# A change to a kernel

A Trainium2 kernel in Tile. Each change is traced through the code before it is run; then its result is given, and at the end why.

## The inputs

The reference program's inputs, by name, type and shape:

~~~text
x: float32 [4, 56, 56, 96]
L0_conv_norm_w: float32 [96]
L0_conv_norm_b: float32 [96]
L0_conv_in_w: float32 [384, 96]
L0_conv_out_w: float32 [96, 192]
L0_conv_ssm_dtw: float32 [4, 192, 12]
L0_conv_ssm_dtb: float32 [4, 192]
L0_conv_ssm_xw: float32 [4, 44, 192]
L0_conv_ssm_Alog: float32 [4, 192, 16]
L0_conv_ssm_D: float32 [4, 192]
L0_conv_dir_w: float32 [4]
L0_conv_norm2_w: float32 [96]
L0_conv_norm2_b: float32 [96]
L0_conv_ffn_w1: float32 [384, 96]
L0_conv_ffn_b1: float32 [384]
L0_conv_ffn_w2: float32 [96, 384]
L0_conv_ffn_b2: float32 [96]
L1_conv_dw_w: float32 [96, 1, 3, 3]
L1_conv_dw_b: float32 [96]
L1_conv_bn1_g: float32 [96]
L1_conv_bn1_b: float32 [96]
L1_conv_bn1_m: float32 [96]
L1_conv_bn1_v: float32 [96]
L1_conv_pw_w: float32 [96, 96]
L1_conv_pw_b: float32 [96]
L1_conv_bn2_g: float32 [96]
L1_conv_bn2_b: float32 [96]
L1_conv_bn2_m: float32 [96]
L1_conv_bn2_v: float32 [96]
L1_conv_ln_g: float32 [96]
L1_conv_ln_b: float32 [96]
L1_conv_in_proj_w: float32 [384, 96]
L1_conv_conv_w: float32 [192, 1, 3, 3]
L1_conv_conv_b: float32 [192]
L1_conv_x_proj_w: float32 [4, 38, 192]
L1_conv_dt_w: float32 [4, 192, 6]
L1_conv_dt_b: float32 [4, 192]
L1_conv_A_logs: float32 [768, 16]
L1_conv_Ds: float32 [768]
L1_conv_out_norm_g: float32 [192]
L1_conv_out_norm_b: float32 [192]
L1_conv_out_proj_w: float32 [96, 192]
L1_conv_fus_w: float32 [96, 192]
L1_conv_fus_b: float32 [96]
L1_conv_fus_ln_g: float32 [96]
L1_conv_fus_ln_b: float32 [96]
L2_attn_Wqkv: float32 [96, 288]
L2_attn_bqkv: float32 [288]
L2_attn_Wff: float32 [96, 96]
L2_attn_bff: float32 [96]
L2_ffn_W1: float32 [384, 96]
L2_ffn_b1: float32 [384]
L2_ffn_W2: float32 [96, 384]
L2_ffn_b2: float32 [96]
L3_attn_Wqkv: float32 [96, 288]
L3_attn_bqkv: float32 [288]
L3_attn_Wff: float32 [96, 96]
L3_attn_bff: float32 [96]
L3_ffn_W1: float32 [384, 96]
L3_ffn_b1: float32 [384]
L3_ffn_W2: float32 [96, 384]
L3_ffn_b2: float32 [96]
~~~

## The kernel

This version passes the check below. Parts that the changes do not touch are left out, as marked.

~~~python
from contextlib import ExitStack
from itertools import chain, cycle
import numpy as np
import concourse.bass as bass
import concourse.tile as tile
from concourse import mybir
from concourse._compat import with_exitstack
from concourse.masks import make_identity
F32 = mybir.dt.float32
F16 = mybir.dt.float16
BF16 = mybir.dt.bfloat16
F8 = mybir.dt.float8e5
AF = mybir.ActivationFunctionType
ALU = mybir.AluOpType
AX = mybir.AxisListType
NB = 4
HS = 56
L = HS * HS
C = 96
DI = 192
NS = 16
NE = 2
NG = 3
NQ = 4
NT = 112
CW = 448
CR = CW // HS
NCW = L // CW
CS = 448
ROW = CS + 2
WIDE = NG * ROW + 2
INNER = slice(2, CS + 2)
NCS = L // CS
RANK = (12, 6)
NW, LATE_NW = 13, 20
NWIN = 5
OWN = ()
OWN_TAIL = ()
SPARE = (0.9, 2.4)
ACT_LIMIT, PE_LIMIT = 4.0, 7.0
BANKS, LATE_BANKS = 2, 4
DEPTH, LATE_DEPTH = 3, 6
WARM, PER_P = 6.8, 1.6
ORDER = (((0, 0), (0, 1), (1, 0), (1, 1)), ((0, 1), (1, 0), (1, 1), (0, 0)))
WD = NE * 128 + NE * C + NE + NE * NQ * NG
EXP_AND_LN = 6
class Cols:
    def __init__(self, rows):
        self.rows, self.parts, self.at, self.n = rows, [], {}, 0
    def add(self, name, a):
        a = np.asarray(a)
        a = a.reshape(a.shape[0], -1)
        if a.shape[0] < self.rows:
            a = np.concatenate([a, np.zeros((self.rows - a.shape[0], a.shape[1]), a.dtype)], 0)
        self.at[name] = (self.n, a.shape[1])
        self.parts.append(a)
        self.n += a.shape[1]
    def array(self):
        return np.ascontiguousarray(np.concatenate(self.parts, 1))
def _in_blocks(w):
    u, z = w[..., :DI], w[..., DI:]
    return np.concatenate([u[..., :128], z[..., :128], u[..., 128:], z[..., 128:]], -1)
def lay_out(i):
    i = {k: np.asarray(v) for k, v in i.items()}
    c96, c128, w96, w128, q96, q128 = Cols(C), Cols(128), Cols(C), Cols(128), Cols(C), Cols(128)
    p0, p1 = "L0_conv_", "L1_conv_"
    for n in ("norm_w", "norm_b", "norm2_w", "norm2_b", "ffn_b2"):
        c96.add("0" + n, i[p0 + n][:, None])
    for n in (
        "dw_b bn1_g bn1_b bn1_m bn1_v pw_b bn2_g bn2_b bn2_m bn2_v ln_g ln_b fus_b fus_ln_g fus_ln_b"
    ).split():
        c96.add("1" + n, i[p1 + n][:, None])
    by_row = lambda w: w.reshape(-1, 32, 3, 3).transpose(2, 1, 0, 3).reshape(C, -1)
    c96.add("1conv_w", by_row(np.concatenate([np.reshape(i[p1 + n], (-1, 9)) for n in ("conv_w", "dw_w")])))
    for l in "23":
        c96.add(l + "bq", i[f"L{l}_attn_bqkv"][:C, None])
# ... lines 77 to 79 left out
    scan = (
        (i[p0 + "ssm_xw"], i[p0 + "ssm_dtw"], i[p0 + "ssm_dtb"], i[p0 + "ssm_Alog"], i[p0 + "ssm_D"]),
        (
            i[p1 + "x_proj_w"],
            i[p1 + "dt_w"],
            i[p1 + "dt_b"],
            i[p1 + "A_logs"].reshape(4, DI, NS),
            i[p1 + "Ds"].reshape(4, DI),
        ),
    )
    wd = np.zeros((2, 4, 128, WD), np.float32)
    for l, (xw, dw, db, al, dd) in enumerate(scan):
        r = RANK[l]
        for k in range(4):
# ... lines 94 to 100 left out
            wt[32 : 32 + r] = dw[k].T
            bias = np.zeros((128, NE), np.float32)
            bias[:C] = db[k].reshape(NE, C).T
            a = al[k].reshape(NE, NG, 32, 4, NQ).transpose(2, 3, 0, 4, 1).reshape(128, -1)
            wd[l, k] = np.concatenate([m.reshape(128, -1), wt, bias, a], 1)
        c128.add(f"{l}D", dd.T.reshape(NE, C, 4).swapaxes(0, 1))
    c128.add("0dir", np.broadcast_to(i[p0 + "dir_w"], (128, 4)))
    c128.add("0b1", i[p0 + "ffn_b1"].reshape(3, 128).T)
    for n, v in (
        ("1conv_b", i[p1 + "conv_b"][:, None]),
        ("1g", i[p1 + "out_norm_g"][:, None]),
        ("1b", i[p1 + "out_norm_b"][:, None]),
    ):
        c128.add(n + "a", v[:128])
        c128.add(n + "b", v[128:])
    w96.add("0in", _in_blocks(i[p0 + "in_w"].T))
    w96.add("1in", _in_blocks(i[p1 + "in_proj_w"].T))
    w96.add("0w1", i[p0 + "ffn_w1"].T)
    w96.add("1pw", i[p1 + "pw_w"])
    f = i[p1 + "fus_w"].T
    w96.add("1fa", f[:C])
    w96.add("1fb", f[C:])
    w96.add("1out", i[p1 + "out_proj_w"])
    w = i[p0 + "out_w"].T
    w128.add("0outa", w[:128])
# ... lines 126 to 137 left out
class Net:
    def __init__(self, ctx, tc, aps, at, out):
        self.tc, self.nc, self.aps, self.at, self.out = tc, tc.nc, aps, at, out
        pool = lambda name, **kw: ctx.enter_context(tc.tile_pool(name=name, **kw))
        self.const = pool("const", bufs=1)
# ... lines 143 to 145 left out
        self.nw, self.nwin, self.depth, self.banks, self.ring = NW, NWIN, DEPTH, BANKS, None
        self.tables = False
        self.both = self.big.tile([C, NE, L], F32, name="U")
        self.U = [self.both[:, e] for e in range(NE)]
        self.Y = [self.big.tile([C, L], F32, name=f"Y{e}") for e in range(NE)]
        self.wp = pool("work", bufs=2)
        self.setup()
        self.dg = None
# ... lines 154 to 159 left out
        d = lambda name, *shape: [self.dram.tile(list(shape), F32, name=f"{name}{i}") for i in range(NB)]
# ... lines 161 to 164 left out
    def open_scans(self):
        self.scan_pool = ExitStack()
        self.sp = self.scan_pool.enter_context(self.tc.tile_pool(name="scan", bufs=2))
    def late(self):
        self.scan_pool.close()
        self.wp = self.pool("late", bufs=2)
        self.nw, self.nwin, self.depth, self.banks = LATE_NW, LATE_DEPTH + 1, LATE_DEPTH, LATE_BANKS
        tags = (("ps", BANKS), ("da0", 1), ("da1", 1), ("da2", 1), ("pp", 1), ("b", 1), ("y", 1))
        self.ring = cycle([t for t in tags for _ in range(t[1])])
    def ps(self):
        tag, bufs = next(self.ring) if self.ring else ("ps", BANKS)
        return self.psum.tile([128, 512], F32, tag=tag, name=tag, bufs=bufs)
    def w(self, rows=128):
        return self.wp.tile([128, CW], F32, tag="w", name="w", bufs=self.nw)[:rows]
    def par(self, group, name):
        a, n = self.at[group][name]
        return self.tiles[group][:, a : a + n]
    def fold(self, name, w, g=None):
        nc = self.nc
        n = w.shape[1]
        o = self.const.tile([C, n], F32, name=name)
        if g is not None:
            nc.vector.tensor_scalar_mul(o, w, g)
            w = o
        ps = self.ps()
        nc.tensor.matmul(ps[:C, :n], self.avg96, w, start=True, stop=True)
        nc.vector.tensor_tensor(o, w, ps[:C, :n], ALU.subtract)
        return o
    def fold_bias(self, name, w, b, extra=None):
        nc = self.nc
        o = self.const.tile([128, 3], F32, name=name)
        ps = self.ps()
        for m in range(3):
            nc.tensor.matmul(ps[:, m : m + 1], w[:, 128 * m : 128 * m + 128], b, start=True, stop=True)
        if extra is None:
            nc.vector.tensor_copy(o, ps[:, :3])
        else:
            nc.vector.tensor_tensor(o, ps[:, :3], extra, ALU.add)
        return o
    def small(self, name, rows, cols, *terms):
        nc = self.nc
        o = self.const.tile([rows, cols], F32, name=name)
        ps = self.ps()
        for i, (a, b) in enumerate(terms):
            nc.tensor.matmul(ps[:rows, :cols], a, b, start=i == 0, stop=i == len(terms) - 1)
        nc.vector.tensor_copy(o, ps[:rows, :cols])
        return o
    def setup(self):
        nc, tc, const = self.nc, self.tc, self.const
        par = self.par
        self.tiles = {}
        for g in ("c96", "c128", "w128"):
            t = const.tile(list(self.aps[g].shape), F32, name=g)
            nc.scalar.dma_start(t, self.aps[g])
            self.tiles[g] = t
        self.qkv = const.tile([C + 1, 2, 3 * C], F32, name="qkv")
        for n in range(2):
            nc.scalar.dma_start(self.qkv[C : C + 1, n, :], self.aps["bqkv"][n : n + 1, :])
        self.ident = const.tile([128, 128], F32, name="ident")
        make_identity(nc, self.ident)
        self.four = const.tile([128, 32], F32, name="four")
        nc.vector.tensor_reduce(self.four, self.ident.rearrange("p (d s) -> p d s", s=4), AX.X, ALU.add)
        self.three = const.tile([C, 32], F32, name="three")
        nc.vector.tensor_reduce(self.three, self.ident[:C, :C].rearrange("p (y d) -> p d y", y=3), AX.X, ALU.add)
        self.avg96 = const.tile([C, C], F32, name="avg96")
        nc.vector.memset(self.avg96, 1.0 / C)
        self.cen96 = const.tile([C, C], F32, name="cen96")
        nc.vector.tensor_tensor(self.cen96, self.ident[:C, :C], self.avg96, ALU.subtract)
        self.avg192 = const.tile([128, C], F32, name="avg192")
        nc.vector.memset(self.avg192, 1.0 / DI)
        self.neg192 = const.tile([128, 128], F32, name="neg192")
        nc.vector.memset(self.neg192, -1.0 / DI)
        self.cen192 = const.tile([128, 128], F32, name="cen192")
        nc.vector.tensor_tensor(self.cen192, self.ident, self.neg192, ALU.add)
        self.power = const.tile([128, 4], F32, name="power")
        nc.vector.memset(self.power, -0.5)
        self.eps = {}
        for e in (1e-5, 1e-6):
            self.eps[e] = const.tile([128, 1], F32, name=f"eps{int(1e6 * e + 0.5)}")
            nc.vector.memset(self.eps[e], e)
        self.mask = const.tile([C, 6, 16], F32, name="mask")
        nc.gpsimd.memset(self.mask, 16.0**-0.5)
        nc.gpsimd.affine_select(
            out=self.mask, in_=self.mask, compare_op=ALU.is_ge, fill=0.0, base=0,
            pattern=[[-16, 6], [0, 16]], channel_multiplier=1,
        )
        nc.gpsimd.affine_select(
            out=self.mask, in_=self.mask, compare_op=ALU.is_ge, fill=0.0, base=15,
            pattern=[[16, 6], [0, 16]], channel_multiplier=-1,
        )
    def fold_weights(self):
        nc, tc, const = self.nc, self.tc, self.const
        par = self.par
        w = const.tile([128, 4], F32, name="wts")
        m = const.tile([128, 1], F32, name="wmax")
        d = par("c128", "0dir")
        nc.vector.tensor_reduce(m, d, AX.X, ALU.max)
        nc.vector.tensor_scalar(w, d, m, None, ALU.subtract)
        nc.scalar.activation(w, w, AF.Exp)
        nc.vector.tensor_reduce(m, w, AX.X, ALU.add)
        nc.vector.reciprocal(m, m)
        nc.vector.tensor_scalar(w, w, m, None, ALU.mult)
        self.cscale = const.tile([128, 4], F32, name="cscale")
        nc.vector.tensor_reduce(m, self.ident[:, : 2 * NS : 2], AX.X, ALU.add)
        nc.vector.tensor_scalar(self.cscale, w, m, None, ALU.mult)
        nc.vector.tensor_scalar(m, m, -1.0, 1.0, ALU.mult, ALU.add)
        nc.vector.tensor_scalar(self.cscale, self.cscale, m, None, ALU.add)
        self.skip = []
        for l in range(2):
            dv = par("c128", f"{l}D")[:C].rearrange("p (e k) -> p e k", e=NE)
            s = const.tile([C, NE], F32, name=f"dsum{l}")
            if l == 0:
                dw = const.tile([C, NE, 4], F32, name="dw")
                nc.vector.tensor_tensor(dw, dv, w[:C].unsqueeze(1).to_broadcast([C, NE, 4]), ALU.mult)
                dv = dw
            nc.vector.tensor_reduce(s, dv, AX.X, ALU.add)
            g = const.tile([C, NE, C], F32, name=f"skip{l}")
            for e in range(NE):
                nc.vector.tensor_scalar_mul(g[:, e], self.ident[:C, :C], s[:, e : e + 1])
            self.skip.append(g)
        bn = {}
        for n, bias in (("bn1", "1dw_b"), ("bn2", "1pw_b")):
            s = const.tile([C, 1], F32, name=n + "s")
            t = const.tile([C, 1], F32, name=n + "t")
            nc.scalar.activation(s, par("c96", f"1{n}_v"), AF.Sqrt, bias=self.eps[1e-5][:C])
            nc.vector.reciprocal(s, s)
            nc.vector.tensor_tensor(s, s, par("c96", f"1{n}_g"), ALU.mult)
            nc.vector.tensor_tensor(t, par("c96", bias), par("c96", f"1{n}_m"), ALU.subtract)
            nc.vector.tensor_tensor(t, t, s, ALU.mult)
            nc.vector.tensor_tensor(t, t, par("c96", f"1{n}_b"), ALU.add)
            bn[n] = (s, t)
        self.bn1 = bn["bn1"]
        self.w1q = const.tile([C, 2, 3, 128], F8, name="w1q")
        self.w2q = const.tile([128, 2, 3, C], F8, name="w2q")
        self.b1q = const.tile([128, 2, 3], F32, name="b1q")
        self.b2q = const.tile([C, 2], F32, name="b2q")
        with tc.tile_pool(name="stage", bufs=1) as st:
            self.sel = const.tile([128, NQ, 128], BF16, name="sel")
            parts = st.tile([128, 128], F32, name="parts")
            nc.vector.tensor_tensor(parts[:, :32], self.ident[:, 64:96], self.ident[:, 96:], ALU.add)
            nc.vector.tensor_tensor(parts[:, :32], parts[:, :32], self.ident[:, :32], ALU.add)
            for q in range(NQ):
                nc.vector.tensor_copy(
                    self.sel[:, q].rearrange("p (d s) -> p d s", s=4),
                    parts[:, 8 * q + 1 : 8 * q + 8 : 2].unsqueeze(1).to_broadcast([128, 32, 4]),
                )
            self.some = self.upper(self.tiles["w128"][:, :CS])
            self.minus = const.tile([128, 64], BF16, name="minus")
            nc.vector.tensor_scalar(self.minus[64:], self.ident[64:, 64:], -1.0, None, ALU.mult)
            self.zeros = const.tile([128, 2 * HS], BF16, name="zeros")
            nc.vector.memset(self.zeros, 0.0)
            t = st.tile([C, 2, 3, 128], F32, name="q96")
            nc.scalar.dma_start(t.rearrange("p l m f -> p (l m f)"), self.aps["q96"])
            nc.vector.tensor_copy(self.w1q, t, saturate=False)
            t = st.tile([128, 2, 3, C], F32, name="q128")
            nc.scalar.dma_start(t.rearrange("p l m f -> p (l m f)"), self.aps["q128"])
            nc.vector.tensor_copy(self.w2q, t, saturate=False)
            for n, l in enumerate("23"):
                t = st.tile([128, 3], F8, name="b1s")
                nc.vector.tensor_copy(t, par("c128", l + "b1"), saturate=False)
                nc.vector.tensor_copy(self.b1q[:, n, :], t)
                t = st.tile([C, 1], F8, name="b2s")
                nc.vector.tensor_copy(t, par("c96", l + "b2"), saturate=False)
                nc.vector.tensor_copy(self.b2q[:, n : n + 1], t)
            t = st.tile(list(self.aps["w96"].shape), F32, name="w96")
# ... lines 330 to 342 left out
            self.wff = const.tile([C, 2, C], F32, name="wff")
            self.wqt = const.tile([C, 2, C], F32, name="wqt")
            for n, l in enumerate("23"):
                f = st.tile([C, 3 * C], F32, name="qkvf")
                w = par("w96", l + "qkv")
                ps = self.ps()
                nc.tensor.matmul(ps[:C, : 3 * C], self.avg96, w, start=True, stop=True)
                nc.vector.tensor_tensor(self.qkv[:C, n], w, ps[:C, : 3 * C], ALU.subtract)
                ps = self.ps()
                nc.tensor.transpose(ps[:C, :C], self.qkv[:C, n, :C], self.ident[:C, :C])
                nc.vector.tensor_copy(self.wqt[:, n], ps[:C, :C])
                nc.vector.tensor_copy(self.wff[:, n], par("w96", l + "ff"))
            s2, t2 = bn["bn2"]
            t = st.tile([C, C], F32, name="pws")
# ... lines 357 to 362 left out
            for n, s in (("a", slice(0, 128)), ("b", slice(128, DI))):
                rows = s.stop - s.start
                y = self.small("wy" + n, rows, C, (out[:, s], par("w96", "1fb")))
                for l, p in ((self.wyg, "1g"), (self.wyb, "1b")):
                    t = const.tile([rows, C], F32, name="w" + p + n)
                    nc.vector.tensor_scalar_mul(t, y, par("c128", p + n)[:rows])
                    l.append(t)
    def in_order(self, a, orient, lo, n):
        a = a.rearrange("p (h w) -> p w h" if orient else "p (h w) -> p h w", w=HS)
        return a[:, lo // HS : (lo + n) // HS, :]
    def pp(self):
        return self.psum.tile([128, 512], F32, tag="pp", name="pp", bufs=1)[:, :CS]
    def project_step(self, ch, e):
        if e == 0:
            ch.ps = self.pp()
        self.nc.tensor.matmul(
            ch.ps.rearrange("p (a b) -> p a b", b=HS), ch.par.wx[:, e],
            self.in_order(self.U[e], ch.orient, ch.c * CS, CS), start=e == 0, stop=e == NE - 1,
        )
    def parameters(self, ch):
        nc, sp = self.nc, self.sp
        if ch.step == 0:
            self.p = p = Step()
            wd = sp.tile([128, WD], F32, name="wd")
# ... lines 387 to 393 left out
            p.na = sp.tile([128, NE, NQ, NG], F32, name="na")
            p.carry = sp.tile([128, NE, NQ, NG], F32, name="carry")
        ch.par = self.p
    def inputs(self, ch):
        if ch.opening:
            assert ch.c in self.loaded
        elif ch.first:
            assert (ch.l, ch.i) in self.ready
        for n in [ch.c] if ch.opening else range(NCS)[:: -1 if ch.rev else 1] if ch.first else ():
            a = slice(n * CS, (n + 1) * CS)
            for e in range(NE):
                self.nc.sync.dma_start(self.U[e][:, a], self.ud[ch.i][C * e : C * e + C, a])
    def rows(self, ch):
        nc, sp, p = self.nc, self.sp, ch.par
        if ch.step == 0:
            na = p.na.rearrange("p e q g -> p (e q g)")
            nc.scalar.activation(na, p.alog, AF.Exp)
            nc.scalar.mul(na, na, -1.0)
        ch.cf = sp.tile([128, CS], F32, name="cf", bufs=3)
        if ch.l == 0:
            nc.scalar.activation(ch.cf, ch.ps, AF.Copy, scale=self.cscale[:, ch.k : ch.k + 1])
        else:
            nc.scalar.copy(ch.cf, ch.ps)
    def step_size(self, ch, e):
        rows = slice(32, 32 + RANK[ch.l])
        ch.pd = self.pp()[:C]
        self.nc.tensor.matmul(ch.pd, ch.par.wt[rows, C * e : C * e + C], ch.cf[rows], start=True, stop=True)
    def softplus(self, ch, e):
        scalar = self.nc.scalar
        if e == 0:
            ch.dtc = self.shifted(C, NE, "dtc", 1)
        scalar.activation(ch.dtc[:, e], ch.pd, AF.Exp, bias=ch.par.dtb[:, e : e + 1])
        if e == NE - 1:
            scalar.activation(ch.dtc, ch.dtc, AF.Ln, bias=1.0)
    def shifted(self, rows, n, name, bufs=2):
        t = self.sp.tile([rows, 2 + n * CS], F32, name=name, bufs=bufs)
        return t[:, 2:].rearrange("p (n t) -> p n t", t=CS)
    def times_u(self, ch):
        ch.duc = self.sp.tile([C, NE, CS], F32, name="duc", bufs=1)
        u = self.both.rearrange("p e (h w) -> p e w h" if ch.orient else "p e (h w) -> p e h w", w=HS)
        lo = ch.c * CS // HS
        in_rows = lambda t: t.rearrange("p e (a b) -> p e a b", b=HS)
        self.nc.gpsimd.tensor_tensor(in_rows(ch.duc), in_rows(ch.dtc), u[:, :, lo : lo + CS // HS], ALU.mult)
    def park(self, t):
        d = self.dram.tile([NE, 32, NG, CS], F32, tag="dd", name="dd", bufs=6)
        for g in range(NG):
            self.nc.sync.dma_start(d[:, :, g].rearrange("e d t -> d e t"), t[32 * g : 32 * g + 32])
        return d
    def spread(self, t, d):
        rows = d.rearrange("d g t -> d (g t)").unsqueeze(1).to_broadcast([32, 4, NG * CS])
        self.nc.sync.dma_start(t.rearrange("p g t -> p (g t)"), rows)
    def spread_dt(self, ch, e):
        ch.dt.append(self.sp.tile([128, NG, CS], F32, name="dt"))
        self.spread(ch.dt[e], ch.dtd[e])
    def spread_du(self, ch, e):
        ch.du.append(self.shifted(128, NG, "du"))
        self.spread(ch.du[e], ch.dud[e])
    def groups(self, t, at):
        return t[:, at : at + NG * ROW].rearrange("p (g t) -> p g t", t=ROW)
    def fetch(self, ch, q):
        t = self.sp.tile([128, 2, CS], F32, name="cb", bufs=5)
        rows = ch.cd[8 * q : 8 * q + 8].rearrange("(s k) t -> s (k t)", k=2)
        self.nc.sync.dma_start(
            t.rearrange("p k t -> p (k t)"), rows.unsqueeze(0).to_broadcast([32, 4, 2 * CS])
        )
        ch.cb.append(t)
    def prepare(self, ch, o):
        nc = self.nc
        if o == -14:
            self.parameters(ch)
        if o == (-14 if ch.opening else -12):
            self.inputs(ch)
        if o == -9:
            ch.cd = self.dram.tile([2 * NS, CS], F32, tag="cd", name="cd", bufs=3)
# ... lines 468 to 481 left out
    def prepare_on_scalar(self, ch, o):
        if o == -10:
            self.rows(ch)
        elif o in (-9, -8):
            part = slice(64 if o == -9 else 96, 128)
            self.nc.scalar.copy(ch.cf[part], ch.ps[part])
        elif o in (-7, -6):
            self.softplus(ch, o + 7)
    def on_tensor(self, ch, o):
        for e in self.projected(ch, o):
            self.project_step(ch, e)
        if o in (-10, -9):
            self.less(ch, 64 if o == -10 else 96)
        elif o in (-8, -7):
            self.step_size(ch, o + 8)
    def projected(self, ch, o):
        return () if o not in (-12, -11) else (o + 12,) if not ch.first else (0, 1) if o == -11 else ()
    def less(self, ch, at):
        self.nc.tensor.matmul(
            ch.ps[at:], self.minus[at:, at - 64 :], self.upper(ch.cf[at:]), start=False, stop=True, skip_group_check=True
        )
    def spread_b(self, ch, q):
        ps = self.psum.tile([128, 512], F32, tag="b", name="b", bufs=1)[:, :CS]
        self.nc.tensor.matmul(ps, self.sel[:, q], self.upper(ch.cf), start=True, stop=True)
        return ps
    def upper(self, x):
        return x.bitcast(BF16).rearrange("p (t h) -> p t h", h=2)[:, :, 1]
    def scans(self):
        nc, sp = self.nc, self.sp
        chunks = []
        for l in range(2):
            for i in range(NB):
                for n, (orient, rev) in enumerate(ORDER[l]):
                    for step in range(NCS):
                        ch = Step()
                        ch.l, ch.i, ch.orient, ch.rev, ch.step = l, i, orient, rev, step
                        ch.k = 2 * orient + rev if l == 0 else orient + 2 * rev
                        ch.c = NCS - 1 - step if rev else step
                        ch.n, ch.first = n, n == 0 and step == 0
                        ch.skip = n == 0
# ... lines 522 to 526 left out
        per = NE * NQ
        da = [self.psum.tile([128, 512], F32, name=f"da{g}")[:, : CS + 4] for g in range(NG)]
        for t in da:
            nc.vector.memset(t, 0.0)
        def steps(n):
            return [(ch, n - per * j) for j, ch in enumerate(chunks[max(0, n // per) : n // per + 3], max(0, n // per))]
        def ahead(n):
            for ch, o in steps(n):
                self.on_tensor(ch, o)
# ... lines 536 to 545 left out
        def decay(n, g):
            if n < len(rounds):
                ch, e, q = rounds[n]
                nc.scalar.activation(da[g][:, INNER], ch.dt[e][:, g], AF.Exp, scale=ch.par.na[:, e, q, g : g + 1])
        def column(t, at):
            return t[:, at : at + 2 * ROW + 1 : ROW]
        def carried(n):
            if n < len(rounds):
                ch, e, q = rounds[n]
                hs[n] = sp.tile([128, WIDE], F32, name="h", bufs=3)
                if not ch.step:
                    return
                nc.scalar.copy(column(hs[n], ROW if ch.rev else 1), ch.par.carry[:, e, q])
        def kept(n):
            ch, e, q = rounds[n]
            if ch.step < NCS - 1:
                nc.scalar.copy(ch.par.carry[:, e, q], column(hs[n], 2 if ch.rev else CS + 1))
        def own(n):
            ch, e, q = rounds[n]
            return NQ * e + q in (OWN_TAIL if ch.l and ch.i else OWN)
        hs, bs = {}, {}
        def tokens(t):
            return self.groups(t, 2)[:, :, :CS]
        def begin(n):
            if n < len(rounds):
                ch, e, q = rounds[n]
                bs[n] = self.spread_b(ch, q)
                if not own(n):
                    nc.gpsimd.tensor_tensor(tokens(hs[n])[:, 2], ch.du[e][:, 2], ch.cb[q][:, 1], ALU.mult)
        def products(n):
            ch, e, q = rounds[n]
            for g in range(3 if own(n) else 2):
                nc.vector.tensor_tensor(tokens(hs[n])[:, g], ch.du[e][:, g], bs[n], ALU.mult)
        def scan(n, g):
            ch, e, q = rounds[n]
            c = 1 if ch.step else 0
            way = slice(CS + 1 + c, 1, -1) if ch.rev else slice(2 - c, CS + 2)
            h = hs[n][:, g * ROW :]
            nc.vector.tensor_tensor_scan(h[:, way], da[g][:, way], h[:, way], 0.0, ALU.mult, ALU.add)
# ... lines 585 to 587 left out
        self.exp_and_ln()
        self.tables = True
        for g in range(NG):
            decay(0, g)
        late = []
        for n, (ch, e, q) in enumerate(rounds):
# ... lines 594 to 602 left out
            for c, o in steps(n):
                self.prepare_on_scalar(c, o)
            ended = late.pop(0) if len(late) == 2 else None
            if ended:
                self.keep_busy(ended[2])
# ... lines 608 to 623 left out
            hc = sp.tile([128, NG, CS], F32, name="hc", bufs=3)
            nc.gpsimd.tensor_tensor(
                hc, tokens(hs[n]), ch.cb[q][:, 0].unsqueeze(1).to_broadcast([128, NG, CS]), ALU.mult,
            )
            late.append((ch, e, q, hc))
# ... lines 629 to 631 left out
        self.keep_sums(ch, e, q)
        yield "C", len(rounds), 0
    def keep_busy(self, q):
        if q:
            self.add_zeros(int(max(0.0, WARM - self.work) + 0.5))
        self.work = 0.0
    def add_zeros(self, n):
        for _ in range(n):
            self.nc.tensor.matmul(self.y[:C], self.zeros[:, :C], self.some, start=False, stop=False)
    def add_up(self, ch, e, q, hc):
        nc = self.nc
        if q == 0:
            self.y = self.psum.tile([128, 512], F32, tag="y", name="y", bufs=1)[:, :CS]
            o = self.y[:C].rearrange("p (a b) -> p a b", b=HS)
            a, w = (self.U[e], self.skip[ch.l][:, e]) if ch.skip else (self.Y[e], self.ident[:C, :C])
            nc.tensor.matmul(o, w, self.in_order(a, ch.orient, ch.c * CS, CS), start=True, stop=False)
            self.add_zeros(2)
        for n, g in enumerate((0, 1, 2, 2)):
            nc.tensor.matmul(
                self.y[32 * n : 32 * n + 32], self.four, hc[:, g], start=n == 3, stop=n == 3 or q == NQ - 1,
            )
    def keep_sums(self, ch, e, q):
        y = self.in_order(self.Y[e], ch.orient, ch.c * CS, CS)
        self.nc.scalar.copy(y, self.y[:C].rearrange("p (a b) -> p a b", b=HS))
        if ch.n < 3:
            return
        s = slice(ch.c * CS, (ch.c + 1) * CS) if ch.orient == 0 else slice(0, L)
        if ch.orient == 0 or ch.last:
            self.nc.sync.dma_start(self.yd[ch.i][C * e : C * e + C, s], self.Y[e][:, s])
        if e == NE - 1:
            self.kept = (ch.l, ch.i, ch.step + 1)
    def factor(self, *x):
        xc = self.ps()[:C, :CW]
        for n, t in enumerate(x):
            self.nc.tensor.matmul(xc, self.cen96, t, start=n == 0, stop=n == len(x) - 1)
        return xc
    def exp_and_ln(self):
        scalar = self.nc.scalar
        scalar.add_instruction(
            mybir.InstLoadActFuncSet(
                name=self.nc.get_next_instruction_name(), engine=mybir.EngineType.Activation, act_func_set_id=EXP_AND_LN
            )
        )
    def squares(self, xc):
        sq = self.w(xc.shape[0])
        self.nc.scalar.activation(sq, xc, AF.Square)
        return sq
    def spread_factor(self, eps, *terms):
        nc = self.nc
        if self.ring:
            ps, f = self.ps()[:C, :CW], terms[0][0][:C]
            for n, (sq, avg) in enumerate(terms):
                nc.tensor.matmul(ps, avg, sq, start=n == 0, stop=n == len(terms) - 1)
            yield "F1 a1.2"
            nc.scalar.activation(f, ps, AF.Ln, bias=self.eps[eps][:C])
            nc.scalar.activation(f, f, AF.Exp, scale=-0.5)
            yield "C0"
            return f
        ps = self.ps()
        blocks = [slice(q * NT, (q + 1) * NT) for q in range(4)]
        for q, b in enumerate(blocks):
            for n, (sq, avg) in enumerate(terms):
                nc.tensor.matmul(ps[:NT, q : q + 1], sq[:, b], avg[:, :1], start=n == 0, stop=n == len(terms) - 1)
        rs = self.wp.tile([NT, 4], F32, name="rs", bufs=12)
        if not self.tables:
            yield "F0 a.3"
            nc.scalar.activation(rs, ps[:NT, :4], AF.Identity, bias=self.eps[eps][:NT])
            nc.gpsimd.tensor_tensor(rs, rs, self.power[:NT], ALU.pow)
            yield "C1 p2.4"
        else:
            yield "F1 a.6"
            nc.scalar.activation(rs, ps[:NT, :4], AF.Ln, bias=self.eps[eps][:NT])
            nc.scalar.activation(rs, rs, AF.Exp, scale=-0.5)
            yield "C1 p2.4"
        ps = self.ps()[:C, :CW]
        for q, b in enumerate(blocks):
            nc.tensor.matmul(
                ps[:, b], rs[:, q : q + 1].to_broadcast([NT, C]), self.ident[:NT, :NT], start=True, stop=True
            )
        return ps
    def normed(self, eps, x, held, out=None):
        xc = self.factor(x)
        yield "F0 a.5"
        sq = self.squares(xc)
        yield "C1 p1"
        f = yield from self.spread_factor(eps, (sq, self.avg96))
        yield f"C{held}"
        out = self.w(C) if out is None else out
        self.nc.vector.tensor_tensor(out, x, f, ALU.mult)
        return out
    def project(self, l, i, xr, s):
        nc = self.nc
        b = self.in_b[l]
        d = (self.ud, self.md)[l][i]
        yield "C2 p2.6"
        ps = []
        for m in (1, 2):
            ps.append(self.ps()[:, :CW])
            nc.tensor.matmul(ps[-1], self.in_w[l][:, 128 * m : 128 * m + 128], xr, start=True, stop=True)
        yield "F1 a3.8"
        t = [self.w(), self.w()]
        nc.scalar.activation(t[0], ps[0], AF.Silu, bias=b[:, 1:2])
        nc.scalar.activation(t[1][64:], ps[1][64:], AF.Silu, bias=b[64:, 2:3])
        self.exp_and_ln()
        yield "F0 a.6"
        nc.scalar.activation(t[1][:64], ps[1][:64], AF.Identity, bias=b[:64, 2:3])
        yield "C1 p1.3"
        p = self.ps()[:, :CW]
        nc.tensor.matmul(p, self.in_w[l][:, :128], xr, start=True, stop=True)
        yield "F0 a.6"
        nc.sync.dma_start(self.zd[i][:128, s], t[0])
        nc.sync.dma_start(self.zd[i][128:, s], t[1][64:])
        nc.sync.dma_start(d[128:, s], t[1][:64])
        t = self.w()
        nc.scalar.activation(t, p, AF.Identity, bias=b[:, 0:1])
        yield "C0"
        nc.sync.dma_start(d[:128, s], t)
    def get(self, d, rows, s):
        t = self.w(rows)
        self.nc.sync.dma_start(t, d[:, s])
        return t
    def diagonals(self, w):
        t = self.wp.tile([C, 3 * NG, 3, 32], F32, name="dg", bufs=1)
        out = []
        for n in range(w.shape[1] // 3):
            for x in range(3):
                self.nc.gpsimd.tensor_scalar_mul(t[:, n, x], self.three, w[:, 3 * n + x : 3 * n + x + 1])
                yield "F0"
            out.append(t[:, n])
        return out
    def conv(self, diag, parts):
        for n, x in enumerate((1, 0, 2)):
            dx = x - 1
            x0, x1 = max(0, -dx), min(HS, HS - dx)
            for block, win, ps, r0, rows in parts:
                o = ps.rearrange("p (a b) -> p a b", b=HS)
                self.nc.tensor.matmul(
                    o[:, :, x0:x1], diag[block][:, x], win[:, r0 : r0 + rows, x0 + dx : x1 + dx],
                    start=n == 0, stop=n == 2,
                )
    def window(self, d, block, c, n=2):
        t = self.wp.tile([C, 2, CR, HS], F32, name="win", bufs=self.nwin)
        rows = d[32 * block : 32 * block + 32 * n].rearrange("(b r) t -> r b t", r=32)
        for y in range(3):
            a = (c * CR + y) * HS
            self.nc.sync.dma_start(
                t[32 * y : 32 * y + 32, :n].rearrange("p b u v -> p b (u v)"), rows[:, :, a : a + CW]
            )
        return t
    def overlap(self, part, n, depth=9, ready=lambda c: True):
        live, c = [], 0
        while live or c < n:
            if self.slot == "C" and c < n and len(self.live) < min(depth, self.depth) and ready(c):
                live.append([part(c), "C0", 0])
                self.live.append(live[-1])
                c += 1
            chosen = []
            for g in live:
# ... lines 790 to 794 left out
                if place[0] == self.slot and held <= self.banks and self.room(act, pe):
                    self.spend(act, pe)
                    g[2] = new
                    chosen.append((act, len(chosen), g))
            for act, n_, g in sorted(chosen):
                g[1] = next(g[0], None)
# ... lines 801 to 804 left out
    def spend(self, act, pe):
        self.work += PER_P * pe
        self.backlog = [a + b for a, b in zip(self.backlog, (act, pe))]
    def half_round(self):
        self.backlog = [max(0.0, a - b) for a, b in zip(self.backlog, SPARE)]
    def room(self, act, pe):
        a, p = self.backlog
        return not self.paced or (act == 0 or a + act <= ACT_LIMIT) and (pe == 0 or p + pe <= PE_LIMIT)
    def load(self, i):
        nc = self.nc
        def part(c):
            s = slice(c * CW, (c + 1) * CW)
            t = self.w(NT)[:, : 4 * C].rearrange("q (t c) -> q t c", t=4)
            nc.sync.dma_start(t, self.aps["x"][i, s].rearrange("(t q) c -> q t c", q=NT))
            yield "C0"
            yield "C1 p2.6"
            ps = self.ps()[:C, :CW]
            for q in range(4):
                nc.tensor.transpose(ps[:, q * NT : (q + 1) * NT], t[:, q, :], self.ident[:NT, :NT])
            yield "F0 a.5"
            x = self.w(C)
            nc.scalar.copy(x, ps)
            yield "C1 p1.3"
            nc.sync.dma_start(self.xd[i][:, s], x)
            xr = yield from self.normed(1e-6, x, 0)
# ... lines 830 to 837 left out
    def middle(self, i):
# ... lines 839 to 845 left out
        def part(c):
            s = slice(c * CW, (c + 1) * CW)
            d, z = self.yd[i], self.zd[i]
            ya, yb, za, zb = self.get(d[:128], 128, s), self.get(d[128:], 64, s), self.get(z[:128], 128, s), self.get(z[128:], 64, s)
            x = self.get(self.xd[i], C, s)
            yield "C0"
            yield "C0"
            nc.gpsimd.tensor_tensor(ya, ya, za, ALU.mult)
            nc.gpsimd.tensor_tensor(yb, yb, zb, ALU.mult)
            yield "C1 p2.6"
            ps = self.ps()[:C, :CW]
            nc.tensor.matmul(ps, par("w128", "0outa"), ya, start=True, stop=False)
            nc.tensor.matmul(ps, par("w128", "0outb")[:64], yb, start=False, stop=True)
            yield "C1 p1.3"
            nc.vector.tensor_tensor(x, x, ps, ALU.add)
            xr = yield from self.normed(1e-6, x, 1)
            g, ps = [], [self.ps()[:, :CW]]
            nc.tensor.matmul(ps[0], self.w1[:, :128], xr, start=True, stop=True)
            yield "F0 a3.2"
            g.append(self.w())
            nc.scalar.activation(g[0], ps[0], AF.Gelu, bias=self.b1[:, :1])
            self.exp_and_ln()
            yield "C2 p2.6"
            for m in (1, 2):
                ps.append(self.ps()[:, :CW])
                nc.tensor.matmul(ps[m], self.w1[:, m * 128 : (m + 1) * 128], xr, start=True, stop=True)
            yield "F0 a3.8"
            for m in (1, 2):
                g.append(self.w())
                nc.scalar.activation(g[m], ps[m], AF.Gelu, bias=self.b1[:, m : m + 1])
            self.exp_and_ln()
            yield "C1 p3.9"
            ps = self.ps()[:C, :CW]
            for m in range(3):
                nc.tensor.matmul(ps, w2[:, m, :], g[m], start=m == 0, stop=m == 2)
            yield "C1 p1.3"
            nc.vector.scalar_tensor_tensor(x, ps, par("c96", "0ffn_b2"), x, ALU.add, ALU.add)
            nc.sync.dma_start(self.xd[i][:, s], x)
# ... lines 884 to 889 left out
        def convolve(c):
            s = slice(c * CW, (c + 1) * CW)
            wins = [self.window(self.mw[i], n, c) for n in (0, 2)]
            yield "C0"
# ... lines 894 to 896 left out
            win = self.window(self.mw[i], 4, c)
            yield "F0 a3.2"
            t = self.w()
            nc.scalar.activation(t, ps, AF.Silu, bias=par("c128", "1conv_ba"))
            self.exp_and_ln()
            yield "C1 p2"
            ps = self.ps()
            o = [ps[64 * h : 64 * h + 64, : CW // 2] for h in range(2)]
# ... lines 905 to 908 left out
            nc.sync.dma_start(self.ud[i][:128, s], t)
            yield "F0 a3.4"
            t = self.w(64)
            for h in range(2):
                nc.scalar.activation(
                    t[:, h * CW // 2 : (h + 1) * CW // 2], o[h], AF.Silu, bias=par("c128", "1conv_bb")[:64]
                )
            self.exp_and_ln()
# ... lines 917 to 920 left out
    def run(self, part):
        got = []
        def whole(_):
            yield "C1"
            got.append((yield from part))
        yield from self.overlap(whole, 1)
        return got[0]
    def branch(self, i):
        nc = self.nc
        def part(c):
            s = slice(c * CW, (c + 1) * CW)
            z = self.zd[i]
            wins = [self.window(self.xw[i], n, c, min(2, NG - n)) for n in (0, 2)]
# ... lines 934 to 938 left out
            self.conv(self.dg, parts)
            yield "F0 a.7"
            fo = self.w(C)
            nc.scalar.activation(fo, ps, AF.Relu, bias=self.bn1[1], scale=self.bn1[0])
            yield "C1 p3.9"
            ps = self.ps()[:C, :CW]
            nc.tensor.matmul(ps, self.wc, fo, start=True, stop=False)
            nc.tensor.matmul(ps, self.wyb[0], za, start=False, stop=False)
            nc.tensor.matmul(ps, self.wyb[1], zb, start=False, stop=True)
            yield "F0 a.6"
            nc.scalar.activation(fo, ps, AF.Identity, bias=self.bf)
            yield "C0"
            nc.sync.dma_start(self.fd[i][:, s], fo)
        yield from self.overlap(part, NCW, 2)
    def fuse(self, i):
        nc = self.nc
        par = self.par
        def part(c):
            s = slice(c * CW, (c + 1) * CW)
            d, z = self.yd[i], self.zd[i]
            za, zb = self.get(z[:128], 128, s), self.get(z[128:], 64, s)
            ya, yb = self.get(d[:128], 128, s), self.get(d[128:], 64, s)
            yield "C0"
            yield "C1 p2.6"
            pa = self.ps()[:, :CW]
            nc.tensor.matmul(pa, self.cen192, ya, start=True, stop=False)
            nc.tensor.matmul(pa, self.neg192[:64], yb, start=False, stop=True)
            yield "F1 a.5"
            sa = self.squares(pa)
            yield "C1 p2.6"
            nc.vector.tensor_tensor(za, za, pa, ALU.mult)
            pb = self.ps()[:64, :CW]
            nc.tensor.matmul(pb, self.neg192[:, :64], ya, start=True, stop=False)
            nc.tensor.matmul(pb, self.cen192[:64, :64], yb, start=False, stop=True)
            yield "F1 a.5"
            nc.scalar.activation(yb, pb, AF.Square)
            yield "C1 p1.5"
            nc.vector.tensor_tensor(zb, zb, pb, ALU.mult)
            fo = self.get(self.fd[i], C, s)
            f = yield from self.spread_factor(1e-5, (sa, self.avg192), (yb, self.avg192[:64]))
            yield "F0 a.5"
            rs = self.w(C)
            nc.scalar.copy(rs, f)
            yield "C1 p2.6"
            ps = self.ps()[:C, :CW]
            nc.tensor.matmul(ps, self.wyg[0], za, start=True, stop=False)
            nc.tensor.matmul(ps, self.wyg[1], zb, start=False, stop=True)
            yield "C1 p2.6"
            nc.vector.tensor_tensor(rs, rs, ps, ALU.mult)
            xc = self.factor(fo, rs)
            yield "F0 a1.1"
            sq = self.squares(xc)
            nc.scalar.activation(fo, xc, AF.Copy, scale=par("c96", "1fus_ln_g"))
            yield "C1 p1"
            f = yield from self.spread_factor(1e-5, (sq, self.avg96))
            yield "C1"
            nc.vector.tensor_tensor(fo, fo, f, ALU.mult)
            x = self.get(self.xd[i], C, s)
            yield "C0"
            nc.gpsimd.tensor_tensor(x, fo, x, ALU.add)
            yield "F0 a.5"
            nc.scalar.activation(x, x, AF.Identity, bias=par("c96", "1fus_ln_b"))
            yield "C1 p1.3"
            nc.sync.dma_start(self.md[i][:C, s], x)
            yield from self.gram(0, i, c, x, s)
        yield from self.overlap(part, NCW, ready=lambda c: self.kept >= (1, i, c + 1))
    def attend(self, i):
        nc = self.nc
        par = self.par
        for n in range(2):
            wq, bq = yield from self.run(self.attention(n, self.g.pop(i)))
            def ffn(c):
                s = slice(c * CW, (c + 1) * CW)
                d = self.md[i][:C]
                x, xr = self.get(d, C, s), self.get(self.xrd[i], C, s)
                yield "C0"
                yield "C1 p1.3"
                ps = self.ps()[:C, :CW]
                nc.tensor.matmul(ps, wq, xr, start=True, stop=True)
                yield "C1 p1.3"
                nc.vector.scalar_tensor_tensor(x, ps, bq, x, ALU.add, ALU.add)
                xc = self.factor(x)
                yield "F0 a1.1"
                sq = self.squares(xc)
                xs = self.w(C)
                nc.scalar.copy(xs, xc)
                yield "C1 p1"
                f = yield from self.spread_factor(1e-5, (sq, self.avg96))
                yield "C1 p.6"
                xq = self.wp.tile([C, CW], F8, name="xq", bufs=self.depth)
                nc.vector.tensor_tensor(xq, xs, f, ALU.mult, saturate=False)
                hq = self.wp.tile([128, 3, CW], F8, name="hq", bufs=self.depth)
                def relu(m, ps):
                    h = self.wp.tile([128, CW], F16, name="h", bufs=2)
                    if m == 1 and self.ring:
                        nc.vector.tensor_copy(h, ps)
                        nc.vector.tensor_scalar(h, h, self.b1q[:, n, m : m + 1], 0.0, ALU.add, ALU.max)
                        nc.vector.tensor_copy(hq[:, m], h, saturate=False)
                        return
                    nc.scalar.copy(h, ps)
                    nc.scalar.activation(h, h, AF.Relu, bias=self.b1q[:, n, m : m + 1])
                    nc.scalar.activation(hq[:, m], h, AF.Copy, saturate=False)
                ps = self.ps()[:, :CW]
                nc.tensor.matmul(ps, self.w1q[:, n, 0, :], xq, start=True, stop=True)
                yield "F0 a1.7"
                relu(0, ps)
                yield "C2 p1.2"
                ps = []
                for m in (1, 2):
                    ps.append(self.ps()[:, :CW])
                    nc.tensor.matmul(ps[-1], self.w1q[:, n, m, :], xq, start=True, stop=True)
                yield "F0 a3.3"
                for m in (1, 2):
                    relu(m, ps[m - 1])
                yield "C1 p1.5"
                ps = self.ps()[:C, :CW]
                for m in range(3):
                    nc.tensor.matmul(ps, self.w2q[:, n, m, :], hq[:, m], start=m == 0, stop=m == 2)
                yield "F0 a1.1"
                y = self.wp.tile([C, CW], F16, name="yq", bufs=self.depth - 1)
# ... lines 1059 to 1079 left out
    def gram(self, n, i, c, x, s):
        nc = self.nc
        xr = self.wp.tile([C + 1, CW], F32, name="xra", bufs=self.depth)
# ... lines 1083 to 1086 left out
        ps = self.ps()
# ... lines 1088 to 1093 left out
        ps = self.ps()[:m, :m]
# ... lines 1095 to 1098 left out
        if c == 0:
            self.g[i] = self.wp.tile([m, m], F32, name="gram", bufs=3)
# ... lines 1101 to 1103 left out
    def attention(self, n, g):
        nc = self.nc
        m = C + 1
        def step(rows, *terms):
            ps = self.ps()[:rows, :C]
            nc.tensor.matmul(ps, *terms, start=True, stop=True)
            o = self.wp.tile([m, C], F32, tag="at", name="at", bufs=2)[:rows]
            return ps, o
        ps, gv = step(m, g, self.qkv[:, n, 2 * C :])
        yield "C1"
        nc.vector.tensor_copy(gv, ps)
        ps, kv = step(C, gv, self.qkv[:, n, C : 2 * C])
        yield "C1"
        nc.vector.tensor_tensor(kv, ps, self.mask.rearrange("p a b -> p (a b)"), ALU.mult)
        ps, p = step(C, kv, self.wff[:, n])
# ... lines 1119 to 1121 left out
        ps = self.ps()[:C, :1]
        nc.tensor.matmul(ps, p, self.par("c96", l + "bq"), start=True, stop=True)
        yield "C1"
        bq = self.wp.tile([C, 1], F32, name="bq", bufs=2)
        nc.vector.tensor_tensor(bq, ps, self.par("c96", l + "bff"), ALU.add)
        ps, _ = step(C, self.wqt[:, n], p)
        yield "C0"
        wq = self.wp.tile([C, C], F32, name="wq", bufs=2)
# ... lines 1130 to 1134 left out
def tile_net(ctx: ExitStack, tc: tile.TileContext, aps, at, out):
    net = Net(ctx, tc, aps, at, out)
    def go_on(lanes):
        return [lane for lane in lanes if next(lane, lane) is not lane]
    def alone(lanes, until=lambda: False):
        net.slot, net.paced = "C", False
        while lanes and not until():
            lanes = go_on(lanes)
            net.slot = "CF"[net.slot == "C"]
        return lanes
# ... lines 1145 to 1153 left out
    E = mybir.EngineType
# ... lines 1155 to 1168 left out
def kernel(**inputs):
# ... lines 1170 to 1172 left out
    data, at = lay_out(inputs)
    nc = _bacc.Bacc("TRN2", target_bir_lowering=False, num_devices=1, dynamic_dma_scratch_size=4096)
    arrays, aps = {}, {}
    for name, a in data.items():
        arrays[f"in_{name}_dram"] = a
        aps[name] = nc.dram_tensor(
            f"in_{name}_dram", a.shape, mybir.dt.from_np(a.dtype), kind="ExternalInput"
        ).ap()
    out = nc.dram_tensor("out_0_dram", (NB, L, C), mybir.dt.from_np(dtype), kind="ExternalOutput").ap()
# ... lines 1182 to 1186 left out
~~~

## The check

Each version is built for the chip and then run in the instruction-level simulator with its race detector on. The run must end, and the outputs must be finite and agree with the reference within bounds. A version can fail by a data race, a semaphore race, a deadlock, NaN or inf, wrong values, a read of memory that it has not written, or a refusal by the build. The simulator fills memory that was never written with NaN and refuses most reads of bytes that still belong to an earlier tile. Tile gives a tile its slot at its first write; tiles of one tag take their slots in the order in which the code first writes them, while other ready work may be reordered; a deadlock over slots is found when the kernel is built.

## Change 1, to the kernel above

~~~diff
--- before.py
+++ after.py
@@ -689,20 +689,30 @@
             return f
         ps = self.ps()
         blocks = [slice(q * NT, (q + 1) * NT) for q in range(4)]
+        if self.tables:
+            for n, (sq, avg) in enumerate(terms):
+                for q, b in enumerate(blocks):
+                    nc.tensor.matmul(
+                        ps[32 * q : 32 * q + 32, :NT], avg[:, :32], sq[:, b], start=n == 0, stop=n == len(terms) - 1
+                    )
+            rs = self.wp.tile([128, NT], F32, name="rsb", bufs=4)
+            yield "F1 a.6"
+            nc.scalar.activation(rs, ps[:, :NT], AF.Ln, bias=self.eps[eps])
+            nc.scalar.activation(rs, rs, AF.Exp, scale=-0.5)
+            yield "C1 p1.4"
+            ps = self.ps()[:C, :CW]
+            for q, b in enumerate(blocks):
+                row = self.ident[:, 32 * q : 32 * q + 1].to_broadcast([128, C])
+                nc.tensor.matmul(ps[:, b], row, rs, start=True, stop=True)
+            return ps
         for q, b in enumerate(blocks):
             for n, (sq, avg) in enumerate(terms):
                 nc.tensor.matmul(ps[:NT, q : q + 1], sq[:, b], avg[:, :1], start=n == 0, stop=n == len(terms) - 1)
-        rs = self.wp.tile([NT, 4], F32, name="rs", bufs=12)
-        if not self.tables:
-            yield "F0 a.3"
-            nc.scalar.activation(rs, ps[:NT, :4], AF.Identity, bias=self.eps[eps][:NT])
-            nc.gpsimd.tensor_tensor(rs, rs, self.power[:NT], ALU.pow)
-            yield "C1 p2.4"
-        else:
-            yield "F1 a.6"
-            nc.scalar.activation(rs, ps[:NT, :4], AF.Ln, bias=self.eps[eps][:NT])
-            nc.scalar.activation(rs, rs, AF.Exp, scale=-0.5)
-            yield "C1 p2.4"
+        rs = self.wp.tile([NT, 4], F32, name="rs", bufs=3)
+        yield "F0 a.3"
+        nc.scalar.activation(rs, ps[:NT, :4], AF.Identity, bias=self.eps[eps][:NT])
+        nc.gpsimd.tensor_tensor(rs, rs, self.power[:NT], ALU.pow)
+        yield "C1 p2.4"
         ps = self.ps()[:C, :CW]
         for q, b in enumerate(blocks):
             nc.tensor.matmul(
~~~

### Trace

1. The diff, in order, all inside `spread_factor` on the path where `self.ring` is unset.
- Hunk part a: a new `if self.tables:` branch. Statistics matmuls write `ps[32q:32q+32, :NT]` (tag "ps", 2 slots), with stationary `avg[:, :32]` and moving `sq[:, b]`; `n` is now the outer loop, `q` the inner.
- Part b: a new SBUF tile "rsb", [128, 112] fp32, bufs=4, in `self.wp`; Ln, with bias `self.eps[eps]`, and Exp act on all 128 partitions.
- Part c: the marker becomes "C1 p1.4"; four broadcast matmuls write `ps[:, b]` of a second "ps" tile, with stationary `ident[:, 32q]` broadcast to [128, 96] and moving `rs`.
- Part d: the non-table path keeps its instructions; tag "rs" drops from bufs=12 to bufs=3, and the old `else` branch is removed.

2. Statistics values. `matmul(out, lhsT, rhs)` gives `lhsT.T @ rhs`. With `normed`, `avg96[:, :32]` is [96, 32] and `sq[:, b]` is [96, 112], so the output is [32, 112]. Row r, column j is the mean of `sq[:, 112q + j]`, equal on all 32 rows. q=0 writes partitions 0–31 for tokens 0–111, q=2 writes 64–95 for tokens 224–335, q=3 writes 96–127 for tokens 336–447. In `fuse`, term 0 is `avg192[:, :32]` [128, 32] against `sa` [128, 112]; term 1 is `avg192[:64][:, :32]` against `yb` [64, 112]. Contraction lengths agree. The sum over 192 channels is scaled by 1/192, as in the old column form.

3. Do the interleaved groups clear each other's written-bits? The order in `fuse` is n=0 for q=0..3 with start, then n=1 for q=0..3 without. The Trainium skill, "PSUM — Partial Sum Buffer", states that a first matmul clears the bits of the whole bank only on the quadrants it writes, and that groups in different quadrants of one bank are independent. The start at q=1 clears partitions 32–63 only; quadrant 0 keeps the bits on columns 0–111 set by q=0. At n=1 every quadrant therefore adds. The slice `32 * q : 32 * q + 32` closes this.

4. Are the tile positions legal, and can the writes collide? Outputs start at 0, 32, 64, 96, and both operands start at partition 0. The Trainium skill, "TensorE: Matmul & The Clock Gate", gives 0/32/64/96 as the valid positions, with the column tile taken from the output's start partition. The four matmuls are different column tiles in different quadrants. Term 0 (K=128) and term 1 (K=64) both start at array row 0, so they are not two row tiles of one tiling mode writing one bank. The same page states that matmuls start and end in program order.

5. First reads. Ln reads `ps[:, :NT]`: 128 partitions by 112 columns, exactly the four blocks of step 2. The bias `self.eps[e]` is [128, 1], fully set by `nc.vector.memset`. `rs` is fully written by Ln, then Exp in place. The argument is variance plus eps, positive on every partition, so all of `rs` is finite. The marker "F1 a.6" and the functions Ln and Exp are the ones the removed branch used, so ScalarE's table needs stay the same.

6. Broadcast. The stationary entry [k, m] is 1 when k = 32q, else 0. The output [96, 112] is `rs[32q, j]` on every row m. For q=0 that is row 0 into columns 0–111; for q=3 it is `ident[:, 96:97]`, row 96, into columns 336–447. Row 32q holds block q's factor. The zero rows multiply finite values by step 5. All four blocks share a bank with start=True; each start clears bits, not data, and nothing accumulates. The stationary operand has partition step one row and free step 0, in SBUF, fp32; a repeated source element reads `ident` only within column 32q. All 448 returned columns are written.

7. PSUM count. Each call takes one "ps" before "F1" and one after "C1", the counts in the markers being unchanged. "p1.4" alters `spend` and `room`, which decide pacing, and through `self.work` the number of zero matmuls in `keep_busy`. The bank accounting in `overlap` lines 790–794 is left out.

8. Slots of "rsb", 4. A tile is written at an "F1 a.6" step and released after the broadcast at the next "C1 p1.4" step. Between them its holder keeps no bank: the statistics bank is released by Ln. Can five tiles be live? `overlap` admits a part only if `len(self.live) < min(depth, self.depth)`, and `self.depth` is DEPTH = 3 until `late()`. `self.live` belongs to `Net`, so it is shared by all lanes. Each part holds at most one "rsb" at a time; `fuse` finishes its first factor before its second. At most 3 are live in code order, against 4 slots. A fifth write in code order follows the code's broadcast of an earlier holder, so its wait points backward. After `late()`, depth is 6, but `self.ring` is set and the function returns before this tile. Removal from `self.live` (lines 801–804) is left out.

9. Slots of "rs", 12 to 3. This path runs only while `self.tables` is false. The same bound applies: parts 0, 1, 2 take slots 0, 1, 2 at their "F0 a.3" steps. Part 3 enters only when `len(self.live)` is below 3, so one earlier part has already emitted its broadcast matmuls. The number of live tiles in code order never passes 3. A part that yields "C1 p2.4" with tables false and resumes after tables turn true still runs the old tail, since the branch was chosen before the yield; its `rs` shape [112, 4] matches that tail.

10. SBUF space. The old tag took 12 slots of 16 bytes, padded to 32: 384 bytes per partition. The new tags take 3 × 32 = 96 and 4 × 448 = 1792, together 1888, a growth of about 1.5 KB in "work". The total cannot be formed: the `big` and `dram` pools and parts of `fold_weights`, `parameters` and `prepare` are left out. `dynamic_dma_scratch_size=4096` suggests that SBUF is tightly packed, so a refusal for space remains possible without following from a printed line.

11. Weighing. No fault follows from the printed lines. The riskiest new access is the interleaved accumulation in one bank for `fuse`, closed by `ps[32 * q : 32 * q + 32, :NT]`, which gives each group its own quadrant. Next come the slot counts, bounded by `min(depth, self.depth)` = 3. The remaining risk is a build refusal for the added 1.5 KB, then a slot deadlock from unseen scheduling lines. The forecast is a pass.

Verdict before the run: it passes the check (chance of passing: 73 in 100).

### Result

The version passed the check. It also gave the right result on a Trainium2 chip.

## Why change 1 passed

A near version failed with a data race:

~~~text
PsumBankConflict: PSUM bank conflict (core 0): PE WRITE(ps_836) and the earlier PE WRITE(ps_836) both use PSUM bank 0, partitions 0-31, and nothing orders them: the earlier instruction is PE instruction #204 and engine PE is only synchronized with PE instructions through #184. PSUM collision: two Tensor Engine matmuls from different row tiles (stationary operands at SBUF partitions 0 and 32, tiling mode 32x128) write the same PSUM bank quadrant (partitions 0-95 and 0-95) without ordering. The PE array runs different row tiles of one tiling mode concurrently; on trn2 this is NRT error 1004 (PSUM_COLLISION) at 4 or more fp32 columns per matmul and silently wrong sums at 1-2 columns.
[cut]
~~~

From that version to this one:

~~~diff
--- before.py
+++ after.py
@@ -233,7 +233,4 @@
         self.avg192 = const.tile([128, C], F32, name="avg192")
         nc.vector.memset(self.avg192, 1.0 / DI)
-        self.pick = const.tile([128, C], F32, name="pick")
-        nc.vector.tensor_reduce(self.pick[:, :1], self.ident[:, ::32], AX.X, ALU.add)
-        nc.vector.tensor_copy(self.pick[:, 1:], self.pick[:, :1].to_broadcast([128, C - 1]))
         self.neg192 = const.tile([128, 128], F32, name="neg192")
         nc.vector.memset(self.neg192, -1.0 / DI)
@@ -706,6 +703,6 @@
             ps = self.ps()[:C, :CW]
             for q, b in enumerate(blocks):
-                r = slice(32 * q, 32 * q + 32)
-                nc.tensor.matmul(ps[:, b], self.pick[r], rs[r], start=True, stop=True)
+                row = self.ident[:, 32 * q : 32 * q + 1].to_broadcast([128, C])
+                nc.tensor.matmul(ps[:, b], row, rs, start=True, stop=True)
             return ps
         for q, b in enumerate(blocks):
~~~

The most fragile place is the broadcast back: four matmuls write `ps[:, b]`, all on partitions 0–95 of one PSUM bank. The line that keeps it right is `row = self.ident[:, 32 * q : 32 * q + 1].to_broadcast([128, C])` used with the whole `rs`. Both operands start at partition 0 and span all 128 rows for every q, so the four matmuls share one row tile. The one-hot column picks row 32q of `rs`.

The near version used `self.pick[r]` and `rs[r]` with `r = slice(32 * q, 32 * q + 32)`, which puts each q in its own 32-row tile. The message names two PE writes to `ps_836`, with stationary operands at partitions 0 and 32, tiling mode 32x128, both on partitions 0–95. The message gives no source line, but these lines and the `pick` tile that they read are all that differs, and the two starts and the 96 output partitions match q=0 and q=1 of that loop.

The rule comes from the message and from the Trainium skill, "PSUM — Partial Sum Buffer", which agree that different row tiles of one tiling mode may not write one bank quadrant unordered; the page adds that different column tiles may share a bank. The statistics writes `ps[32 * q : 32 * q + 32, :NT]` are column tiles, each in its own quadrant. The near version on the chip: not run.

The trace in hindsight. Steps 3 and 4 closed the statistics matmuls by quadrant and column tile. Step 6 gave the broadcast's values correctly but never put the row-tile question to it; the near version shows that this was the nearest fault, closed because `row` and `rs` span partitions 0–127. Step 11 ranked the interleaved accumulation first instead. Steps 7 to 10 rested on left-out lines, and step 8 assumed that `self.live` is shared by all lanes. The result settles the open doubts: the 1504 added bytes (1888 − 384) fit, "rsb" with 4 slots and "rs" with 3 build without deadlock, and the step-0 stationary operand is accepted and gave right results on the chip.

To carry over. When several matmuls write column ranges of one PSUM bank on the same partitions, check the start partition and height of each stationary operand: 32-row slices starting at 0, 32, 64, 96 are different row tiles and collide when nothing orders them. A full-height one-hot operand keeps them in one row tile.
